# A change to a kernel

A Trainium2 kernel in raw Bass. Each change is traced through the code before it is run; then its result is given, and at the end why.

## The inputs

From the reference program:

~~~python
kernel_name = 'mk_perceiver_d1_seqx_r4_8da7d9'
~~~

The reference program's inputs, by name, type and shape:

~~~text
x: float32 [2, 256, 512]
ctx_512: float32 [2, 4096, 128]
L0_xattn_Wq: float32 [2048, 512]
L0_xattn_w_kc_q: float32 [16, 128, 384]
L0_xattn_w_kc_kv: float32 [16, 128, 128]
L0_xattn_W_qr: float32 [16, 384, 64]
L0_xattn_W_kr: float32 [16, 128, 64]
L0_xattn_Wo: float32 [512, 2048]
L0_attn_Wq: float32 [512, 512]
L0_attn_Wk: float32 [512, 512]
L0_attn_Wv: float32 [512, 512]
L0_attn_Wo: float32 [512, 512]
L0_ffn_wq_gate: int32 [1408, 512]
L0_ffn_s_gate: float32 [1408]
L0_ffn_wq_up: int32 [1408, 512]
L0_ffn_s_up: float32 [1408]
L0_ffn_wq_down: int32 [512, 1408]
L0_ffn_s_down: float32 [512]
~~~

## The kernel

This version passes the check below. Parts that the changes do not touch are left out, as marked.

~~~python
from contextlib import ExitStack
import numpy as np
import concourse.bass as bass
from concourse import mybir
F32 = mybir.dt.float32
F32R = mybir.dt.float32r
F16 = mybir.dt.float16
BF16 = mybir.dt.bfloat16
I32 = mybir.dt.int32
ALU = mybir.AluOpType
ACT = mybir.ActivationFunctionType
AX_X = mybir.AxisListType.X
P = 128
B, S, D = 2, 256, 512
NT = B * S // P
DC = D // P
H = 16
L = 4096
DCQ, R = 384, 64
QC = DCQ // P
CHUNK = 1024
NCH = L // CHUNK
HALF = 512
LB = L // P
TPH = S // P
NSTEP = NCH * TPH
PIECE = 512
NP = L // PIECE
HID = 1408
HC = HID // P
DK = D // H
NG = P // 8
EPS = 1e-5
ZERO_POINT = 128.0
PSCALE = 2.0 ** 14
EXP_BITS = 0x7F800000
EXP_ONE = 1 << 23
AHEAD = 9
# ... lines 39 to 44 stand in the diff
WO_COL = 1 + 2 * H
ROPE_TURNS = (1, 0, 2)
ROPE_STEPS = 9
NQT = B * H * TPH
def build(nc, x, ctx_kv, wq_t, w_kcq, w_qr, w_kr, w_kckv, wo_t, cos_q, sin_q, cos_k, sin_k,
          w_mix, w_gu, w_dn, s_gu, s_dn, out):
    with ExitStack() as stack:
        def sem(name):
            return stack.enter_context(nc.semaphore(name))
        def sb(st, name, shape, dt=F32):
            return st.enter_context(nc.sbuf_tensor(name, shape, dt))
        ps_s = stack.enter_context(nc.psum_tensor("ps_s", [P, 4, HALF], F32))
        ps_t = stack.enter_context(nc.psum_tensor("ps_t", [P, 2, HALF], F32))
        ps_o = stack.enter_context(nc.psum_tensor("ps_o", [P, 2, HALF], F32))
        ident = sb(stack, "ident", [P, P])
        rstd = sb(stack, "rstd", [P, NT])
# ... lines 61 to 67 left out
        with ExitStack() as st:
            ctx16 = sb(st, "ctx16", [P, NQT, 2, P], F16)
            wo16 = sb(st, "wo16", [P, H, 2, D], F16)
        arena = sb(stack, "arena", [P, 2 * H * B * S])
        qctx = arena[:, 0:H * B * S]
        wo_abs = arena[:, H * B * S:2 * H * B * S]
        with ExitStack() as st:
            hT = sb(st, "hT", [P, 2, HC * S], F32R)
        with ExitStack() as st:
            wmix_lo = sb(st, "wmix_lo", [P, 3 * DC * D], F32R)
        with ExitStack() as st:
            kn = sb(st, "kn", [P, B, NP, 2, PIECE], F16)
        kvr = sb(stack, "kvr", [P, B, L])
# ... lines 81 to 84 left out
        with ExitStack() as keys:
            kt0 = sb(keys, "kt0", [P, NP, 2, PIECE], F16)
            kn_raw = sb(keys, "kn_raw", [P, PIECE])
            period = kn_raw[:, 0:P]
            ones = sb(keys, "ones", [P, P])
            kmax = sb(keys, "kmax", [P, NP + 1])
            qsum = sb(keys, "qsum", [P, 2 * H])
            bound = sb(keys, "bound", [P, WO_COL + 1])
            power = sb(keys, "power", [P, 4, WO_COL + 1], I32)
            kscale = power[:, 2, 0:1].bitcast(F32)
            kunscale = power[:, 3, 0:1].bitcast(F32)
            wscale = power[:, 2, WO_COL:WO_COL + 1].bitcast(F32)
            wunscale = power[:, 3, WO_COL:WO_COL + 1].bitcast(F32)
            unscale = sb(keys, "unscale", [P, H])
            against = sb(keys, "against", [P, H])
            with ExitStack() as once:
                x_in1 = sb(once, "x_in1", [P, NT, D])
# ... lines 102 to 104 left out
            kt1 = sb(keys, "kt1", [P, NP, 2, PIECE], F16)
            with ExitStack() as st:
                cs_k = sb(st, "cs_k", [P, 2, 2, PIECE])
                krot = sb(st, "krot", [P, B, PIECE])
# ... lines 109 to 114 left out
                wot_s = sb(st, "wot_s", [P, 2, D])
# ... lines 116 to 124 left out
                xn = qcos[:, :, :, :].rearrange("p i c s -> p (i c s)")[:, 0:NT * D]\
                    .rearrange("p (t d) -> p t d", d=D)
            with ExitStack() as st:
                nmax = sb(st, "nmax", [P, 2, NCH])
                nrow = sb(st, "nrow", [P, 2, 1])
                rsum = sb(st, "rsum", [P, 2, NCH])
# ... lines 131 to 143 left out
        xres = sb(stack, "xres", [P, NT, D])
        late = sb(stack, "late", [P, H, P])
        with ExitStack() as st:
            wdn_raw = sb(st, "wdn_raw", [P, HC, D], I32)
        with ExitStack() as st:
            wdn = sb(st, "wdn", [P, HC, D], F32R)
            yn = sb(st, "yn", [P, 2, D])
            nT_hi = sb(st, "nT_hi", [P, DC, TPH, P], F32R)
            nT_lo = sb(st, "nT_lo", [P, DC, TPH, P], F32R)
            wmix_hi = sb(st, "wmix_hi", [P, 3 * DC * D], F32R)
# ... lines 154 to 165 left out
        wmix = kvr[:, :, :].rearrange("p b c -> p (b c)")
# ... lines 167 to 197 left out
        qsum_ok = sem("qsum_ok")
        wsum_ok = sem("wsum_ok")
        bound_mm = sem("bound_mm")
        bound_ok = sem("bound_ok")
        power_ok = sem("power_ok")
        krope = sem("krope")
        kt_in = [sem(f"kt_in{c}") for c in range(NCH)]
        kt_next = sem("kt_next")
        knh_done = sem("knh_done")
        kn_done = sem("kn_done")
        s_done = sem("s_done")
        m_done = sem("m_done")
        exp_done = sem("exp_done")
        pt_in = [sem(f"pt_in{i}") for i in range(TURNED)]
        hi_done = sem("hi_done")
        lo_done = sem("lo_done")
        pv_done = sem("pv_done")
        nrow_done = sem("nrow_done")
        pair_ok = sem("pair_ok")
        lsum_ok = sem("lsum_ok")
        lrec_ok = sem("lrec_ok")
# ... lines 219 to 226 stand in the diff
        q_ready = sem("q_ready")
        wmix_in = [sem(f"wmix_in{m}") for m in range(4)]
        wdn_in = sem("wdn_in")
        wgu_in = [sem(f"wgu_in{j}") for j in range(HC)]
        full = sem("full")
        out_full = sem("out_full")
        out_free = sem("out_free")
        wmixh_ok = sem("wmixh_ok")
        wmixl_ok = sem("wmixl_ok")
        vh_ok = sem("vh_ok")
        act_free = sem("act_free")
        dve_free = sem("dve_free")
        res_ok = sem("res_ok")
        part_ok = sem("part_ok")
        yn_ok = sem("yn_ok")
# ... lines 242 to 247 left out
        nh_ok = sem("nh_ok")
        hid_ok = sem("hid_ok")
        hh_ok = sem("hh_ok")
        h_ok = sem("h_ok")
        dsc_ok = sem("dsc_ok")
        y_ok = sem("y_ok")
        y_out = sem("y_out")
        block = stack.enter_context(nc.Block())
        x_v = x.rearrange("b (u p) d -> p (b u) d", p=P)
        out_v = out.rearrange("b (u p) d -> p (b u) d", p=P)
        kv_v = ctx_kv.rearrange("b (p c) d -> p b (c d)", c=LB)
        def slot(k):
            i = k % RING
            return ps_t[:, :, :] if i == 0 else ps_s[:, 2 * i - 2:2 * i, :]
        def flat(banks):
# ... lines 263 to 268 stand in the diff
            return p_both[:, n % RING, 1, :]
        def bank(item):
            i = TAIL.index(item) % BANKS
            return ps_s[:, i, :] if i < 4 else ps_t[:, i - 4, :] if i < 6 else ps_o[:, 0, :]
        def out_bank(t):
            return bank(("c", t)) if t < 3 else ps_o[:, 1, :]
        def mixed_of(t, j, a):
            u = t % 2
            return bank(("o", t, j))[u * DK:(u + 1) * DK, :]\
                .rearrange("p (g h a s) -> p g h a s", g=4, h=4, a=4)[:, :, :, a, :]
        def mixed_to(t, j, a):
            dst = mixT[a * DK:(a + 1) * DK, 4 * (t % 2):4 * (t % 2) + 4, j * 32:(j + 1) * 32]
            return dst.rearrange("p h (g s) -> p g h s", g=4)
        def of_head(item, a, u):
            return bank(item)[a * DK:(a + 1) * DK, :].rearrange("p (h u g s) -> p h u g s", h=2, u=TPH, s=8)[:, :, u]
        def by_head(dst, n, a, u):
            return dst[u * DK:(u + 1) * DK].rearrange("p g (h a s) -> p h a g s", a=4, s=8)[:, 2 * n:2 * n + 2, a]
        KN_DONE = B * NP
        NCHUNK = NQT * NCH
        T0 = 4 * H
        @block.sync
        def _(sp):
# ... lines 291 to 296 left out
            def load_rest(h, i):
                for dst, src in ((wkckv_s, w_kckv), (wot_s, wo_t)):
                    sp.dma_start(dst[:, i, :],
                                 src[bass.ds(h, 1), :, :].rearrange("h p n -> p (h n)")).then_inc(wrest_in[i], 16)
            def load_turn(p, i):
                for m, src in ((0, cos_k), (1, sin_k)):
                    sp.dma_start(cs_k[:, i, m, :], src[:, bass.ds(p * PIECE, PIECE)]).then_inc(cs_in[i], 16)
                cols = slice(p * PIECE, (p + 1) * PIECE)
                sp.dma_start(kvr[:, :, cols], kv_v[:, :, cols]).then_inc(cs_in[i], 16)
# ... lines 306 to 330 left out
            for h in range(H - 2):
                refill(h, h % 2)
                if h < NP - 2:
# ... lines 334 to 347 left out
            def turn_keys(b, p, done):
                sp.wait_ge(kn_done, b * NP + p + 1)
                sp.dma_start(kt[b][:, p].rearrange("d a (c l) -> d (a c) l", l=P),
                             kn[:, b, p].rearrange("l a k -> l (a k)"), transpose=True).then_inc(done, 16)
            for p in range(NP):
                turn_keys(0, p, kt_in[p // 2])
            def turn_contexts(p):
                sp.wait_ge(ctx_done, 2 * (p + 1))
# ... lines 356 to 358 left out
            def load_mix(m):
                cols = slice(m * DC * D, (m + 1) * DC * D)
                sp.dma_start(wmix[:, cols], w_mix[:, cols]).then_inc(wmix_in[m], 16)
            for n in range(NCHUNK):
                turn_exponents(n)
                if n % 8 == 2 and 1 <= n // 8 <= NP:
# ... lines 365 to 369 left out
            sp.wait_ge(pv_done, NCHUNK)
# ... lines 371 to 389 left out
        def _(pool):
# ... lines 391 to 406 left out
            def norm_root(norm):
# ... lines 408 to 410 left out
                nc.gpsimd.tensor_scalar(nmr[:, t:t + 1], mv[:, t, 0:1], rstd[:, t:t + 1], -1.0,
                                        ALU.mult, ALU.mult).then_inc(nmr_ok, 1)
            inverse_root(0, NT, 1)
            def kv_rope(p, i, k):
                pool.wait_ge(cs_in[i], 48 * k)
                kv = kvr[:, :, bass.ds(p * PIECE, PIECE)]
                halves = kv.rearrange("p b (k a d) -> p b k a d", a=2, d=P // 2)
                rot = krot[:, :, :].rearrange("p b (k a d) -> p b k a d", a=2, d=P // 2)
                sn = cs_k[:, i, 1, :].rearrange("p (k a d) -> p k a d", a=2, d=P // 2)
                for a in range(2):
                    nc.gpsimd.tensor_tensor(rot[:, :, :, a, :], halves[:, :, :, 1 - a, :],
                                            sn[:, :, a, :].unsqueeze(1).to_broadcast([P, B, PIECE // P, P // 2]),
                                            ALU.mult).then_inc(krope, 1)
                pool.drain()
                nc.gpsimd.tensor_tensor(kv, kv, cs_k[:, i, 0, :].unsqueeze(1).to_broadcast([P, B, PIECE]),
                                        ALU.mult).then_inc(krope, 1)
                pool.drain()
                nc.gpsimd.tensor_tensor(kv, kv, krot[:, :, :], ALU.add).then_inc(krope, 1)
                pool.drain()
# ... lines 430 to 443 stand in the diff
                i, h = t % 3, t // TPH % H
                nc.gpsimd.tensor_tensor(q_raw[:, :], qctx[:, t * P:(t + 1) * P],
                                        power[:, 2, 1 + h:2 + h].bitcast(F32).to_broadcast([P, P]),
                                        ALU.mult).then_inc(q_scaled, 1)
                pool.drain()
                if t >= 3:
                    pool.wait_ge(s_done, NCH * (t - 2))
                nc.gpsimd.tensor_copy(q_hi[:, i, :], q_raw[:, :]).then_inc(qh_done, 1)
                pool.drain()
                nc.gpsimd.tensor_tensor(q_lo[:, i, :], q_raw[:, :], q_hi[:, i, :], ALU.subtract).then_inc(q_ready, 1)
                pool.drain()
            def row_sum(t):
                i = t % 2
                pool.wait_ge(exp_done, NCH * (t + 1))
                nc.gpsimd.tensor_tensor(pair_sum[:, :], rsum[:, i, 0:2], rsum[:, i, 2:4], ALU.add).then_inc(pair_ok, 1)
                pool.wait_ge(pair_ok, t + 1)
                nc.gpsimd.tensor_scalar(lsum[:, i, :], pair_sum[:, 0:1], pair_sum[:, 1:2], PSCALE, ALU.add,
                                        ALU.mult).then_inc(lsum_ok, 1)
                pool.wait_ge(lsum_ok, t + 1)
# ... lines 463 to 496 stand in the diff
        @block.scalar
        def _(act):
            act.dma_start(x_in1[:, 2:4, :], x_v[:, 2:4, :]).then_inc(x_in[1], 16)
            act.wait_ge(mask_mm, 1)
            nc.scalar.copy(mask[:, :], ps_o[:, 0, 0:P]).then_inc(mask_ok, 1)
            def round_wq(i, k):
                act.wait_ge(wq_in[i], 16 * k)
                nc.scalar.copy(wq_hi[:, i, :, :], wq_s[:, i, :, :]).then_inc(wqh_ok, 1)
            def take_qhk(h, i):
                act.wait_ge(a_done, h + 1)
                nc.scalar.copy(qhk[:, i, :], ps_t[:, 0, :]).then_inc(qhk_ok, 1)
            def take_d(h):
                act.wait_ge(d_done, h + 1)
                nc.scalar.copy(wo_abs[:, h * D:(h + 1) * D], ps_o[:, 1, :]).then_inc(d_ok, 1)
            def take_qr(p):
                act.wait_ge(r_done, p + 1)
                nc.scalar.copy(qr_s[:, :], ps_o[:, 0, :] if p == H // 2 - 1 else ps_t[:, 1, :]).then_inc(qr_ok, 1)
            def take_qabs(p):
                act.wait_ge(c_done, 2 * p + 2)
                for h in (2 * p, 2 * p + 1):
                    last = p == H // 2 - 1
                    src = ps_o[:, 1 if last else 0, :] if h % 2 == 0 else ps_o[:, 0, :] if last else ps_s[:, 3, :]
                    dst = qctx.rearrange("p (b c) -> p b c", b=B)[:, :, h * S:(h + 1) * S]
# ... lines 520 to 527 stand in the diff
                    src = qctx.rearrange("p (b c) -> p b c", b=B)[:, :, h * S:(h + 1) * S]
                    nc.scalar.activation(q_size[:, :].rearrange("p (b s) -> p b s", b=B), src, ACT.Abs,
# ... lines 530 to 536 stand in the diff
                    nc.scalar.activation(q_size[:, :], wo_abs[:, h * D:(h + 1) * D], ACT.Abs,
# ... lines 538 to 544 stand in the diff
                act.wait_ge(xnT_mm, c + 1)
                nc.scalar.copy(xnT_hi[:, c, :], ps_s[:, c, :]).then_inc(xnTh_ok, 1)
            take_d(0)
            round_wq(1, 1)
            take_qhk(0, 0)
            take_qhk(1, 1)
            round_wq(0, 2)
            take_qhk(2, 0)
            take_d(1)
            for p in range(H // 2 - 1):
                round_wq(1, p + 2)
                take_qhk(2 * p + 3, 1)
                if p:
                    size_queries(p - 1)
                take_d(2 * p + 2)
                take_qr(p)
                if p == 4:
                    take_bound(0, 0, 1)
                if p == 6:
                    take_bound(1, 1, 1 + SOON)
                if 2 * p + 4 < H:
                    round_wq(0, p + 3)
# ... lines 567 to 577 stand in the diff
                    act.wait_ge(pt_in[(n - RING) % TURNED], 16 * ((n - RING) // TURNED + 1))
                act.wait_ge(exp_done, n + 1)
                nc.scalar.mul(p_hi(n), prob[:, n % 2, :], PSCALE).then_inc(hi_done, 1)
            def exponents(n):
                i, c, t = n // NCH % 2, n % NCH, n // NCH
                act.wait_ge(nrow_done, t + 1)
                if c == 0 and t >= 2:
                    act.wait_ge(pair_ok, t - 1)
                if n >= 2:
# ... lines 587 to 592 stand in the diff
                p = t // TPH
                if p >= 2:
                    act.wait_ge(ctx_in[p % 2], 16 * (p // 2))
                nc.scalar.mul(c_both[:, p % 2, t % TPH, 0, :], ps_o[:, t % 2, 0:P],
                              lrec[:, t % 2, :]).then_inc(ctx_half, 1)
# ... lines 598 to 608 stand in the diff
            take_context(NQT - 1)
            def normalise(norm):
                k, t = NORMS.index(norm), norm[1]
                act.wait_ge(nmr_ok, k + 1)
                before = [FULL[m] for m in NORMS[:k] if m[1] % 2 == t % 2]
                if before:
                    act.wait_ge(full, max(before))
                nc.scalar.activation(yn[:, t % 2, :], xres[:, t, :], ACT.Identity, bias=nmr[:, t:t + 1],
                                     scale=rstd[:, t:t + 1]).then_inc(yn_ok, 1)
            def take(item, dst):
                act.wait_ge(full, FULL[item])
                nc.scalar.copy(dst, bank(item)).then_inc(act_free, 1)
            def heads(name, p, n, dst):
                act.wait_ge(full, FULL[name, p, n])
                for u in range(TPH):
                    for a in range(4):
                        last = nc.scalar.copy(by_head(dst, n, a, u), of_head((name, p, n), a, u))
                last.then_inc(act_free, 1)
            def half_values(p, n):
                act.wait_ge(full, FULL["v", p, n])
                for u in range(TPH):
                    for a in range(2):
                        last = nc.scalar.copy(by_head(vT, n, a, u), of_head(("v", p, n), a, u))
                last.then_inc(vh_ok, 1)
            def split_mix(m):
                act.wait_ge(wmix_in[m], 16)
                cols = slice(m * DC * D, (m + 1) * DC * D)
                nc.scalar.copy(wmix_hi[:, cols], wmix[:, cols]).then_inc(wmixh_ok, 1)
            def values(t):
                take(("vt", t), vtok[:, t % 2, :, :].rearrange("p g d -> p (g d)"))
            def mixed(t, j):
                act.wait_ge(full, FULL["o", t, j])
                for a in range(4):
                    last = nc.scalar.copy(mixed_to(t, j, a), mixed_of(t, j, a))
                last.then_inc(act_free, 1)
            def norm_columns(norm):
                t = norm[1]
                act.wait_ge(full, FULL[norm])
                nc.scalar.copy(nT_hi[:, :, t % 2, :],
                               bank(norm).rearrange("p (c s) -> p c s", c=DC)).then_inc(nh_ok, 1)
            def shift_gu(j):
                n = 2 * DC * P
                act.wait_ge(wgu_in[j], 16)
                cols = slice(j * n, (j + 1) * n)
                nc.scalar.activation(wgu[:, cols], wgu_raw[:, cols], ACT.Copy, bias=-ZERO_POINT, scale=1.0).then_inc(wgu_ok, 1)
            def shift_down(k):
# ... lines 655 to 657 left out
                n = HC * D // 4
                cols = slice(k * n, (k + 1) * n)
                nc.scalar.activation(w[:, cols], raw[:, cols], ACT.Copy, bias=-ZERO_POINT, scale=1.0).then_inc(wdn_ok, 1)
            def silu_gate(p, j):
# ... lines 662 to 665 left out
                nc.scalar.activation(gact[:, n % 2, :], bank(("gu", p, j))[:, 0:S], ACT.Silu,
                                     scale=sgu[:, j, 0:1]).then_inc(gact_ok, 1)
            def round_hidden(p, j):
# ... lines 669 to 672 left out
                nc.scalar.copy(hT_hi[:, j * S:(j + 1) * S], hid[:, n % 2, :]).then_inc(hh_ok, 1)
# ... lines 674 to 727 left out
        def _(dve):
# ... lines 729 to 736 left out
            def wq_low(h, i):
                dve.wait_ge(wqh_ok, h + 1)
                nc.vector.tensor_tensor(wq_lo[:, i, :, :], wq_s[:, i, :, :], wq_hi[:, i, :, :].bitcast(F32),
                                        ALU.subtract).then_inc(wq_ok, 1)
            wq_low(0, 0)
            dve.wait_ge(rstd_ok, 1)
            for t in range(NT):
                nc.vector.tensor_scalar(xn[:, t, :], x_in1[:, t, :], mv[:, t, 0:1], rstd[:, t:t + 1],
                                        ALU.subtract, ALU.mult).then_inc(xn_ok, 1)
            def q_rope(h):
# ... lines 747 to 751 left out
                def by_sine(src, p0, p1):
                    dst = (1, 0, 2)[src]
                    sn = sinq[p1, dst, :]
                    return nc.vector.tensor_tensor(r[p0, dst, :, :], q[p1, src, :, :],
                                                   sn.unsqueeze(1).to_broadcast([sn.shape[0], B, S]), ALU.mult)
                def by_cosine(c):
                    nc.vector.tensor_tensor(q[:, c], q[:, c], cosq[:, c, :].unsqueeze(1).to_broadcast([P, B, S]),
                                            ALU.mult).then_inc(rope, 1)
# ... lines 760 to 780 left out
            def largest_key(p):
                dve.wait_ge(krope, 4 * (p + 1))
                nc.vector.tensor_reduce(kmax[:, bass.ds(p, 1)], kvr[:, :, bass.ds(p * PIECE, PIECE)],
                                        mybir.AxisListType.XY, ALU.max,
                                        apply_absolute_value=True).then_inc(kmax_ok, 1)
            for c in range(DC):
                dve.wait_ge(xnTh_ok, c + 1)
                nc.vector.tensor_tensor(xnT_lo[:, c, :], ps_s[:, c, :], xnT_hi[:, c, :].bitcast(F32),
                                        ALU.subtract).then_inc(xnT_ok, 1)
# ... lines 790 to 792 left out
            for p in range(NP):
# ... lines 794 to 796 left out
            dve.wait_ge(kmax_ok, NP)
            nc.vector.tensor_reduce(kmax[:, NP:NP + 1], kmax[:, 0:NP], AX_X, ALU.max).then_inc(kmax_ok, 1)
            for h in range(NP + 2, NP + 4):
                wq_low(h, h % 2)
                q_rope(h - 1)
            def powers(k, c0, c1, done):
                dve.wait_ge(bound_ok, k + 1)
                nc.vector.tensor_scalar(power[:, 0, c0:c1], bound[:, c0:c1].bitcast(I32), EXP_BITS, None,
                                        ALU.bitwise_and).then_inc(power_ok, 1)
                dve.wait_ge(power_ok, done + 1)
                nc.vector.tensor_scalar(power[:, 1, c0:c1], power[:, 0, c0:c1], float(15 * EXP_ONE), -1.0, ALU.max,
                                        ALU.mult).then_inc(power_ok, 1)
                dve.wait_ge(power_ok, done + 2)
                nc.vector.tensor_scalar(power[:, 2, c0:c1], power[:, 1, c0:c1], float(268 * EXP_ONE), None,
                                        ALU.add).then_inc(power_ok, 1)
                nc.vector.tensor_scalar(power[:, 3, c0:c1], power[:, 1, c0:c1], -1.0, -float(14 * EXP_ONE), ALU.mult,
                                        ALU.add).then_inc(power_ok, 1)
            def back_to_scores(k, c0, c1, last, done):
                powers(k, c0, last, done)
                dve.wait_ge(power_ok, done + 4)
                heads = slice(c0 - 1, c1 - 1)
                nc.vector.tensor_scalar(unscale[:, heads], power[:, 3, c0:c1].bitcast(F32), kunscale, None,
                                        ALU.mult).then_inc(power_ok, 1)
                dve.wait_ge(power_ok, done + 5)
                nc.vector.tensor_scalar(against[:, heads], unscale[:, heads], -1.0, None, ALU.mult).then_inc(power_ok, 1)
            def largest_weights():
                dve.wait_ge(bound_ok, 3)
                nc.vector.tensor_reduce(bound[:, WO_COL:WO_COL + 1], bound[:, 1 + H:WO_COL], AX_X,
                                        ALU.max).then_inc(power_ok, 1)
                dve.wait_ge(power_ok, 4 + 6 + 1)
            powers(0, 0, 1, 0)
            for h in range(NP + 4, H):
                wq_low(h, h % 2)
                q_rope(h - 1)
            back_to_scores(1, 1, 1 + SOON, 1 + SOON, 4)
            q_rope(H - 1)
            def take_lo(n):
                dve.wait_ge(hi_done, n + 1)
                nc.vector.scalar_tensor_tensor(out=p_lo(n), in0=prob[:, n % 2, :], scalar=PSCALE,
                                               in1=p_hi(n), op0=ALU.mult, op1=ALU.subtract).then_inc(lo_done, 1)
            def chunk_maximum(n):
                dve.wait_ge(s_done, n + 1)
                i, c = n // NCH % 2, n % NCH
                if c == 0 and n >= 2 * NCH:
                    dve.wait_ge(nrow_done, n // NCH - 1)
                h = head_of(n)
                if n >= KEPT:
                    dve.wait_ge(exp_done, n - KEPT + 1)
                nc.vector.tensor_scalar(sized[:, n % KEPT, :], flat(slot(n)), against[:, h:h + 1], None, ALU.mult,
                                        ALU.min, accum_out=nmax[:, i, c:c + 1]).then_inc(m_done, 1)
            def row_maximum(t):
                dve.wait_ge(m_done, NCH * (t + 1))
# ... lines 849 to 854 stand in the diff
                nc.vector.scalar_tensor_tensor(out=c[:, 1, :], in0=ps_o[:, t % 2, 0:P], scalar=lrec[:, t % 2, :],
                                               in1=c[:, 0, :], op0=ALU.mult, op1=ALU.subtract).then_inc(ctx_done, 1)
            def layer_norm(norm):
                k = NORMS.index(norm)
                kind, t = norm
                if kind == "x":
                    dve.wait_ge(x_again[t], 16)
                    if t < 3:
                        dve.wait_ge(full, FULL["c", t])
                    else:
                        dve.wait_ge(out_full, 1)
                    nc.vector.scalar_tensor_tensor(out=xres[:, t, :], in0=out_bank(t), scalar=un_out[:, :],
                                                   in1=xres[:, t, :], op0=ALU.mult, op1=ALU.add).then_inc(out_free, 1)
                    dve.wait_ge(out_free, t + 1)
                else:
# ... lines 870 to 872 left out
                    dve.wait_ge(dve_free, FREE["mo", t])
                nc.vector.bn_stats(stats[:, t, :], xres[:, t, :]).then_inc(st_ln, 1)
                dve.wait_ge(st_ln, 2 * NT + 2 * k + 1)
                nc.vector.bn_aggr(mv[:, t, :], stats[:, t, :]).then_inc(st_ln, 1)
                dve.wait_ge(st_ln, 2 * NT + 2 * k + 2)
                nc.vector.tensor_scalar(mv[:, t, 1:2], mv[:, t, 1:2], EPS, None, ALU.add).then_inc(var_ok, 1)
            def look_ahead(n):
                chunk_maximum(n)
                if n % NCH == NCH - 1:
                    row_maximum(n // NCH)
            for n in range(FIRST):
                look_ahead(n)
            for n in range(NCHUNK):
                if n + FIRST < NCHUNK:
                    look_ahead(n + FIRST)
# ... lines 888 to 894 stand in the diff
            context_low(NQT - 2)
            context_low(NQT - 1)
            def keys_of_heads(p, n):
                dve.wait_ge(full, FULL["k", p, n])
                for u in range(TPH):
                    for a in range(4):
                        last = nc.vector.tensor_copy(by_head(kT, n, a, u), of_head(("k", p, n), a, u))
                last.then_inc(dve_free, 1)
            def half_values(p, n):
                dve.wait_ge(full, FULL["v", p, n])
                for u in range(TPH):
                    for a in range(2, 4):
                        if u == TPH - 1 and a == 3:
                            dve.wait_ge(vh_ok, 2 * p + n + 1)
                        last = nc.vector.tensor_copy(by_head(vT, n, a, u), of_head(("v", p, n), a, u))
# ... lines 910 to 915 left out
            def mix_low(m):
                dve.wait_ge(wmixh_ok, m + 1)
                cols = slice(m * DC * D, (m + 1) * DC * D)
                nc.vector.tensor_tensor(wmix_lo[:, cols], wmix[:, cols], wmix_hi[:, cols].bitcast(F32),
                                        ALU.subtract).then_inc(wmixl_ok, 1)
            def same_token(t, j):
# ... lines 922 to 924 left out
                nc.vector.tensor_tensor(same[:, t % 2, :, :], bank(("s", t, j)).rearrange("p (g s) -> p g s", g=4),
                                        mask[:, :].unsqueeze(1).to_broadcast([P, 4, P]), ALU.mult).then_inc(dve_free, 1)
            def norm_low(norm):
                t = norm[1]
                dve.wait_ge(nh_ok, NORM_TURNS.index(norm) + 1)
                nc.vector.tensor_tensor(nT_lo[:, :, t % 2, :], bank(norm).rearrange("p (c s) -> p c s", c=DC),
                                        nT_hi[:, :, t % 2, :].bitcast(F32), ALU.subtract).then_inc(dve_free, 1)
            def gate_up(p, j):
# ... lines 933 to 936 left out
                nc.vector.scalar_tensor_tensor(out=hid[:, n % 2, :], in0=bank(("gu", p, j))[:, S:2 * S],
                                               scalar=sgu[:, j, 1:2], in1=gact[:, n % 2, :], op0=ALU.mult,
                                               op1=ALU.mult).then_inc(dve_free, 1)
            def hidden_low(p, j):
                n = HC * p + j
                dve.wait_ge(hh_ok, n + 1)
                cols = slice(j * S, (j + 1) * S)
                nc.vector.tensor_tensor(hT_lo[:, cols], hid[:, n % 2, :], hT_hi[:, cols].bitcast(F32),
                                        ALU.subtract).then_inc(h_ok, 1)
            def finish(t):
# ... lines 947 to 949 left out
                nc.vector.tensor_tensor(dsc, bank(("down", t)), sdn, ALU.mult).then_inc(dve_free, 1)
# ... lines 951 to 1007 left out
        def _(pe):
            pe.wait_ge(const_ok, 5)
            pe.wait_ge(period_ok, 2)
            nc.tensor.matmul(ps_o[:, 0, 0:P], period, period, start=True, stop=True).then_inc(mask_mm, 1)
# ... lines 1012 to 1031 left out
            def value_weights(h):
# ... lines 1033 to 1035 left out
                nc.tensor.matmul(ps_o[:, 1, :], wkckv_s[:, h % 2, :], wot_s[:, h % 2, :],
                                 start=True, stop=True).then_inc(d_done, 1)
            def q_rotated(p):
# ... lines 1039 to 1045 left out
                o = ps_o[:, 0, :] if last_pair else ps_t[:, 1, :]
# ... lines 1047 to 1051 left out
            def q_absorbed(p):
# ... lines 1053 to 1060 left out
                if p in (4, 6):
                    pe.wait_ge(bound_ok, 1 if p == 4 else 2)
                for i in range(2):
                    o = ps_o[:, 1 if last_pair else 0, :] if i == 0 else ps_o[:, 0, :] if last_pair else ps_s[:, 3, :]
                    rows = slice(i * R, (i + 1) * R)
                    nc.tensor.matmul(o, wkr_s[rows, p % 2, :], qr_s[rows, :], start=True, stop=True).then_inc(c_done, 1)
            def add_up(o, parts):
                nc.tensor.matmul(o, ones[:, :], parts, start=True, stop=True).then_inc(bound_mm, 1)
# ... lines 1069 to 1081 left out
            for p in range(H // 2 - 1):
# ... lines 1083 to 1086 left out
                if p == 4:
                    pe.wait_ge(qabs_ok, 2 * p)
                    pe.wait_ge(kmax_ok, NP + 1)
                    add_up(ps_o[:, 0, 0:1], kmax[:, NP:NP + 1])
                if p == 6:
                    pe.wait_ge(qsum_ok, SOON)
                    add_up(ps_o[:, 0, 0:SOON], qsum[:, 0:SOON])
# ... lines 1094 to 1107 left out
            def scores(n):
                b, t, c = n // (NCHUNK // B), n // NCH, n % NCH
                free_slot(n)
                if c == 0:
                    pe.wait_ge(q_ready, t + 1)
                if t == 0:
                    pe.wait_ge(kt_in[c], 16 * 2)
                elif n == NCHUNK // B:
                    pe.wait_ge(kt_next, 16 * NP)
                for a in range(2):
                    o = slot(n)[:, a, :]
                    hi, lo = kt[b][:, 2 * c + a, 0, :], kt[b][:, 2 * c + a, 1, :]
                    nc.tensor.matmul(o, q_hi[:, t % 3, :], hi, start=True, stop=False)
                    nc.tensor.matmul(o, q_hi[:, t % 3, :], lo, start=False, stop=False)
                    last = nc.tensor.matmul(o, q_lo[:, t % 3, :], hi, start=False, stop=True)
                last.then_inc(s_done, 1)
            def weighed_keys(n):
                b, t, c = n // (NCHUNK // B), n // NCH, n % NCH
                if c == 0 and t >= 2:
                    pe.wait_ge(ctx_done, t - 1)
                if n < NCH:
                    pe.wait_ge(kn_done, 2 * (n + 1))
                elif n == NCHUNK // B:
                    pe.wait_ge(kn_done, KN_DONE)
                o = ps_o[:, t % 2, 0:P]
                pe.wait_ge(pt_in[n % TURNED], 16 * (n // TURNED + 1))
                pt_hi, pt_lo = pt_both[:, n % TURNED, 0], pt_both[:, n % TURNED, 1]
                per = PIECE // P
                for k in range(CHUNK // P):
                    p, keys = 2 * c + k // per, slice(k % per * P, (k % per + 1) * P)
                    nc.tensor.matmul(o, pt_hi[:, k, :], kn[:, b, p, 0, keys], start=(n % NCH + k == 0), stop=False)
                    nc.tensor.matmul(o, pt_hi[:, k, :], kn[:, b, p, 1, keys], start=False, stop=False)
                for k in range(CHUNK // P):
                    p, keys = 2 * c + k // per, slice(k % per * P, (k % per + 1) * P)
                    last = nc.tensor.matmul(o, pt_lo[:, k, :], kn[:, b, p, 0, keys], start=False,
                                            stop=(c == NCH - 1 and k == CHUNK // P - 1))
                last.then_inc(pv_done, 1)
            scores(0)
            scores(1)
            scores(2)
            q_rotated(H // 2 - 1)
            scores(3)
            q_absorbed(H // 2 - 1)
            for n in range(4, AHEAD):
                scores(n)
            pe.wait_ge(qabs_ok, H)
            def empty(item):
# ... lines 1155 to 1163 left out
                elif k == 6:
                    pe.wait_ge(ctx_done, NQT)
                else:
                    pe.wait_ge(m_done, NCHUNK)
                return bank(item)
            def context_head(t, h):
                if h == 0:
                    for i in range(2):
                        pe.wait_ge(ctx_in[i], 16 * (NQT // 8) * (t // TPH + 1))
                    if t < 3:
                        empty(("c", t))
                    else:
                        pe.wait_ge(ctx_done, NQT)
                    pe.wait_ge(wo_done, H)
                n = ctx_tile(t, h) // P
                o = out_bank(t)
                nc.tensor.matmul(o, ctx16[:, n, 0, :], wo16[:, h, 0, :], start=(h == 0), stop=False)
                nc.tensor.matmul(o, ctx16[:, n, 0, :], wo16[:, h, 1, :], start=False, stop=False)
                last = nc.tensor.matmul(o, ctx16[:, n, 1, :], wo16[:, h, 0, :], start=False, stop=(h == H - 1))
                if h == H - 1:
                    last.then_inc(full if t < 3 else out_full, 1)
# ... lines 1185 to 1197 stand in the diff
                            context_head(0, h)
            def turn(item, src):
                o = empty(item)
                for k in range(4):
                    last = nc.tensor.transpose(o[:, k * P:(k + 1) * P], src(k), ident[:, :])
                last.then_inc(full, 1)
            def turn_norm(kind, t):
                pe.wait_ge(yn_ok, NORMS.index((kind, t)) + 1)
                turn((kind, t), lambda c: yn[:, t % 2, c * P:(c + 1) * P])
            def mix_in(p, names):
                pe.wait_ge(dve_free, FREE["x", 2 * p + 1])
                for name in names:
                    m = "qkv".index(name)
                    pe.wait_ge(wmixl_ok, m + 1)
                    for n in range(2):
                        o = empty((name, p, n))
                        for i in range(2):
                            for c in range(DC):
                                w = (m * DC + c) * D + (2 * n + i) * P
                                cols = o[:, i * S:(i + 1) * S]
                                hi = nT_hi[:, c, :, :].rearrange("p u s -> p (u s)")
                                lo = nT_lo[:, c, :, :].rearrange("p u s -> p (u s)")
                                nc.tensor.matmul(cols, wmix_hi[:, w:w + P], hi, start=(c == 0), stop=False)
                                nc.tensor.matmul(cols, wmix_hi[:, w:w + P], lo, start=False, stop=False)
                                last = nc.tensor.matmul(cols, wmix_lo[:, w:w + P], hi, start=False,
# ... lines 1223 to 1256 left out
            def mix_out(t):
# ... lines 1258 to 1260 left out
                for c in range(DC):
                    last = nc.tensor.matmul(o, mixT[:, 4 * (t % 2) + c, :],
                                            wmix[:, (3 * DC + c) * D:(3 * DC + c + 1) * D],
# ... lines 1264 to 1374 left out
def kernel(x, ctx_512, L0_xattn_Wq, L0_xattn_w_kc_q, L0_xattn_w_kc_kv, L0_xattn_W_qr, L0_xattn_W_kr,
# ... lines 1376 to 1390 left out
    ins = {
# ... lines 1392 to 1399 left out
        "wo_t": np.asarray(L0_xattn_Wo).T.reshape(H, P, D),
# ... lines 1401 to 1404 left out
        "w_mix": np.concatenate([np.asarray(w).reshape(DC, P, D).transpose(1, 0, 2).reshape(P, DC * D)
                                 for w in (L0_attn_Wq, L0_attn_Wk, L0_attn_Wv, L0_attn_Wo)], axis=1),
        "w_gu": np.stack([gate, up]).transpose(2, 3, 0, 1, 4).reshape(P, HC * 2 * DC * P),
        "w_dn": np.asarray(L0_ffn_wq_down).T.reshape(HC, P, D).transpose(1, 0, 2).reshape(P, HC * D),
# ... lines 1409 to 1418 left out
    out = nc.dram_tensor("out_dram", [B, S, D], F32, kind="ExternalOutput").ap()
# ... lines 1420 to 1422 left out
~~~

## The check

Each version is built for the chip and then run in the instruction-level simulator with its race detector on. The run must end, and the outputs must be finite and agree with the reference within bounds. A version can fail by a data race, a semaphore race, a deadlock, NaN or inf, wrong values, a read of memory that it has not written, or a refusal by the build. The simulator fills memory that was never written with NaN and refuses most reads of bytes that still belong to an earlier tile. The race detector takes semaphore waits and drains, with what follows from them, as order. Queue order serves between TensorE's matmuls and transposes, except in the row-tile case below; on another engine it does not order a compute instruction's write after an earlier compute instruction's read, whatever the distance. It also counts as data races, when nothing orders them, two engines on one PSUM bank and 32-partition quadrant, reads included; two matmuls from different row tiles of one tiling mode into one bank and quadrant; and two Pool instructions in which different Q7 cores both read or both write the same 16 partitions, the cores being counted from each operand's start partition. A wait on an engine's compute instruction covers its earlier compute instructions. Most reads of SBUF or PSUM bytes last written under another tensor's name are refused, padding included.

## Change 1, to the kernel above

~~~diff
--- before.py
+++ after.py
@@ -39,6 +39,9 @@
 FIRST = 5
 KEPT = 6
 DRAIN = 8
+SPLIT_FROM, SPLIT_EVERY = 7, 8
+EARLY_SIZES = 4
+SPLITS = NP + H
 RING = 3
 TURNED = 4
 SOON = 12
@@ -219,8 +222,8 @@
         ctx_half = sem("ctx_half")
         ctx_done = sem("ctx_done")
         ctx_in = [sem(f"ctx_in{i}") for i in range(2)]
-        wo_sized = sem("wo_sized")
-        wo_half = sem("wo_half")
+        split_raw = sem("split_raw")
+        split_half = sem("split_half")
         wo_done = sem("wo_done")
         qh_done = sem("qh_done")
         q_scaled = sem("q_scaled")
@@ -263,6 +266,11 @@
             return banks.rearrange("p a c -> p (a c)")
         def head_of(n):
             return n // (NCH * TPH) % H
+        def split_place(k):
+            if k < NP:
+                return kvr[:, 1, k * PIECE:(k + 1) * PIECE], kn[:, 1, k, 0, :], kn[:, 1, k, 1, :], kscale
+            h = k - NP
+            return wo_abs[:, h * D:(h + 1) * D], wo16[:, h, 0, :], wo16[:, h, 1, :], wscale
         def p_hi(n):
             return p_both[:, n % RING, 0, :]
         def p_lo(n):
@@ -430,14 +438,14 @@
             with pool.Fori(0, NP // 2) as pair:
                 kv_rope(2 * pair, 0, pair + 1)
                 kv_rope(2 * pair + 1, 1, pair + 1)
-            def split_keys(b, p):
+            def split_keys(p):
                 cols = slice(p * PIECE, (p + 1) * PIECE)
-                nc.gpsimd.tensor_tensor(kn_raw[:, :], kvr[:, b, cols], kscale.to_broadcast([P, PIECE]),
+                nc.gpsimd.tensor_tensor(kn_raw[:, :], kvr[:, 0, cols], kscale.to_broadcast([P, PIECE]),
                                         ALU.mult).then_inc(knh_done, 1)
                 pool.drain()
-                nc.gpsimd.tensor_copy(kn[:, b, p, 0, :], kn_raw[:, :]).then_inc(knh_done, 1)
+                nc.gpsimd.tensor_copy(kn[:, 0, p, 0, :], kn_raw[:, :]).then_inc(knh_done, 1)
                 pool.drain()
-                nc.gpsimd.tensor_tensor(kn[:, b, p, 1, :], kn_raw[:, :], kn[:, b, p, 0, :],
+                nc.gpsimd.tensor_tensor(kn[:, 0, p, 1, :], kn_raw[:, :], kn[:, 0, p, 0, :],
                                         ALU.subtract).then_inc(kn_done, 1)
                 pool.drain()
             def split_query(t):
@@ -463,34 +471,21 @@
                 if t >= 2:
                     pool.wait_ge(ctx_done, t - 1)
                 nc.gpsimd.tensor_tensor(lrec[:, i, :], lsum[:, i, :], minus[:, :], ALU.pow).then_inc(lrec_ok, 1)
-            def split_weights(h):
-                nc.gpsimd.tensor_tensor(kn_raw[:, :], wo_abs[:, h * D:(h + 1) * D], wscale.to_broadcast([P, D]),
-                                        ALU.mult).then_inc(wo_sized, 1)
-                pool.drain()
-                nc.gpsimd.tensor_copy(wo16[:, h, 0, :], kn_raw[:, :]).then_inc(wo_half, 1)
-                pool.drain()
-                nc.gpsimd.tensor_tensor(wo16[:, h, 1, :], kn_raw[:, :], wo16[:, h, 0, :],
-                                        ALU.subtract).then_inc(wo_done, 1)
-                pool.drain()
             pool.wait_ge(power_ok, 4)
             pool.wait_ge(mask_mm, 1)
             for p in range(NP):
-                split_keys(0, p)
+                split_keys(p)
             pool.wait_ge(power_ok, 4 + 6)
             pool.wait_ge(d_done, H)
             for t in range(3):
                 split_query(t)
             for t in range(NQT):
-                if t == NCH:
+                if t == 3 * NCH:
                     pool.wait_ge(power_ok, 4 + 6 + 8)
                     pool.wait_ge(qabs_ok, H)
                 if t + 3 < NQT:
                     split_query(t + 3)
                 row_sum(t)
-                if t % 2 and t // 2 < NP:
-                    split_keys(1, t // 2)
-                if 2 * NP <= t < 2 * NP + H:
-                    split_weights(t - 2 * NP)
             norm_root(("x", 0))
             for norm in NORMS[1:]:
                 norm_root(norm)
@@ -520,8 +515,8 @@
                     nc.scalar.copy(dst, src.rearrange("p (b s) -> p b s", b=B)).then_inc(qabs_ok, 1)
             def size_queries(p):
                 act.wait_ge(qabs_ok, 2 * p + 2)
-                if p:
-                    act.wait_ge(wsum_ok, 2 * p)
+                if p == H // 2 - 2:
+                    act.wait_ge(wsum_ok, 2 * EARLY_SIZES)
                 for h in (2 * p, 2 * p + 1):
                     if h:
                         act.wait_ge(qsum_ok, h)
@@ -530,7 +525,7 @@
                                          accum_out=qsum[:, h:h + 1]).then_inc(qsum_ok, 1)
             def size_weights(p):
                 act.wait_ge(d_ok, 2 * p + 2)
-                act.wait_ge(qsum_ok, 2 * p + 2)
+                act.wait_ge(qsum_ok, H - 4 if p < EARLY_SIZES else H)
                 for h in (2 * p, 2 * p + 1):
                     if h:
                         act.wait_ge(wsum_ok, h)
@@ -538,7 +533,7 @@
                                          accum_out=qsum[:, H + h:H + h + 1]).then_inc(wsum_ok, 1)
             def take_bound(k, c0, c1):
                 act.wait_ge(bound_mm, k + 1)
-                src = ps_o[:, 0 if k < 2 else 1, 0:c1 - c0]
+                src = ps_o[:, 0, 0:c1 - c0] if k < 2 else ps_o[:, 1, 2 * P:2 * P + c1 - c0]
                 nc.scalar.copy(bound[:, c0:c1], src).then_inc(bound_ok, 1)
             round_wq(0, 1)
             for c in range(DC):
@@ -567,11 +562,9 @@
                     take_qhk(2 * p + 4, 0)
                 take_d(2 * p + 3)
                 take_qabs(p)
-                if p:
-                    size_weights(p - 1)
-            size_queries(H // 2 - 2)
             take_qr(H // 2 - 1)
-            size_weights(H // 2 - 2)
+            for p in range(EARLY_SIZES):
+                size_weights(p)
             take_qabs(H // 2 - 1)
             def take_hi(n):
                 if n >= RING:
@@ -587,6 +580,20 @@
                     act.wait_ge(lo_done, n - 1)
                 nc.scalar.activation(prob[:, n % 2, :], sized[:, n % KEPT, :], ACT.Exp, bias=nrow[:, i, :],
                                      scale=-1.0, accum_out=rsum[:, i, c:c + 1]).then_inc(exp_done, 1)
+            def scale_up(k):
+                if k:
+                    act.wait_ge(kn_done, NP + min(k, NP))
+                    if k > NP:
+                        act.wait_ge(wo_done, k - NP)
+                else:
+                    act.wait_ge(kn_done, NP)
+                if k == NP:
+                    act.wait_ge(power_ok, 4 + 6 + 8)
+                src, _, _, scale = split_place(k)
+                nc.scalar.mul(kn_raw[:, :], src, scale).then_inc(split_raw, 1)
+            def high_half(k):
+                act.wait_ge(split_raw, k + 1)
+                nc.scalar.copy(split_place(k)[1], kn_raw[:, :]).then_inc(split_half, 1)
             def take_context(t):
                 act.wait_ge(pv_done, NCH * (t + 1))
                 act.wait_ge(lrec_ok, t + 1)
@@ -598,11 +605,17 @@
             for n in range(NCHUNK):
                 exponents(n)
                 take_hi(n)
-                if n == 2:
-                    size_queries(H // 2 - 1)
-                    size_weights(H // 2 - 1)
-                if n == 5:
+                if n in (2, 4):
+                    size_queries(H // 2 - 3 + n // 2)
+                if 6 <= n < 6 + 2 * (H // 2 - EARLY_SIZES) and n % 2 == 0:
+                    size_weights(EARLY_SIZES + (n - 6) // 2)
+                if n == 5 * NCH + 3:
                     take_bound(2, 1 + SOON, WO_COL)
+                k = (n - SPLIT_FROM) // SPLIT_EVERY
+                if 0 <= k < SPLITS and (n - SPLIT_FROM) % SPLIT_EVERY == 0:
+                    scale_up(k)
+                if 0 <= k < SPLITS and (n - SPLIT_FROM) % SPLIT_EVERY == 1:
+                    high_half(k)
                 if n % NCH == 0 and n >= 2 * NCH:
                     take_context(n // NCH - 2)
             take_context(NQT - 2)
@@ -849,6 +862,11 @@
                 if t >= 2:
                     dve.wait_ge(exp_done, NCH * (t - 1))
                 nc.vector.tensor_reduce(nrow[:, t % 2, :], nmax[:, t % 2, :], AX_X, ALU.min).then_inc(nrow_done, 1)
+            def low_half(k):
+                dve.wait_ge(split_half, k + 1)
+                _, hi, lo, _ = split_place(k)
+                nc.vector.tensor_tensor(lo, kn_raw[:, :], hi, ALU.subtract)\
+                  .then_inc(kn_done if k < NP else wo_done, 1)
             def context_low(t):
                 dve.wait_ge(ctx_half, t + 1)
                 c = c_both[:, t // TPH % 2, t % TPH]
@@ -888,7 +906,10 @@
                 if n % NCH == 1 and n >= 2 * NCH:
                     context_low(n // NCH - 2)
                 take_lo(n)
-                if n == 7:
+                k = (n - SPLIT_FROM) // SPLIT_EVERY
+                if 0 <= k < SPLITS and (n - SPLIT_FROM) % SPLIT_EVERY == 2:
+                    low_half(k)
+                if n == 6 * NCH + 1:
                     largest_weights()
                     back_to_scores(2, 1 + SOON, 1 + H, WO_COL + 1, 4 + 6 + 1)
                     nc.vector.tensor_scalar(un_out[:, :], wunscale, kunscale, None, ALU.mult).then_inc(power_ok, 1)
@@ -1185,13 +1206,11 @@
             for n in range(NCHUNK):
                 if n + AHEAD < NCHUNK:
                     scores(n + AHEAD)
-                if n == NCH:
-                    pe.wait_ge(bound_ok, 3)
                 weighed_keys(n)
-                if n == 1:
+                if n == 4 * NCH + 1:
                     pe.wait_ge(qsum_ok, H)
                     pe.wait_ge(wsum_ok, H)
-                    add_up(ps_o[:, 1, 0:WO_COL - 1 - SOON], qsum[:, SOON:2 * H])
+                    add_up(ps_o[:, 1, 2 * P:2 * P + WO_COL - 1 - SOON], qsum[:, SOON:2 * H])
                 if n >= NCHUNK - DRAIN:
                     for h in range(H):
                         if h * DRAIN // H == n - (NCHUNK - DRAIN):
~~~

### Trace

1. Hunks in order.
 - Constants: SPLIT_FROM 7, SPLIT_EVERY 8, EARLY_SIZES 4, SPLITS = 8 + 16 = 24.
 - Semaphores wo_sized and wo_half become split_raw and split_half.
 - split_place(k) gives kvr/kn batch 1 slices for k < 8, then wo_abs/wo16 slices.
 - Pool: split_keys is limited to batch 0, split_weights is removed, and the power_ok wait moves from t == 4 to t == 12.
 - Scalar: size_queries and size_weights get new waits and places. take_bound(2) reads ps_o bank 1 at columns 256 onward, at n == 23. scale_up and high_half are added.
 - Vector: low_half is added; largest_weights moves from n == 7 to n == 25.
 - Tensor: `pe.wait_ge(bound_ok, 3)` at n == NCH is removed; the third add_up moves from n == 1 to n == 17 and to ps_o[:, 1, 256:276].

2. Size counters. The scalar loop over p = 0..6 runs size_queries(0..5), so qsum_ok reaches 12. size_weights(0..3) waits `H - 4` = 12 and brings wsum_ok to 8. At n = 2, size_queries(8-3+1 = 6) waits wsum_ok 8; at n = 4, size_queries(7) runs, and qsum_ok is 16. At n = 6, 8, 10, 12, size_weights(4..7) waits qsum_ok 16, and wsum_ok reaches 16. Is the scratch q_size rewritten unordered? Each h waits for the previous count, and the switches wait for 12, 8 and 16. Those waits order the writes.

3. Column counts. The third sum takes qsum[:, 12:32], 20 columns, and WO_COL - 1 - SOON = 33 - 1 - 12 = 20. take_bound(2, 13, 33) copies 20. The columns 256:276 stay inside one 512-column bank, so the shapes agree.

4. power_ok. powers(0) gives 4, back_to_scores(1) gives 10, largest_weights 11, back_to_scores(2) 17, un_out 18. scale_up(8) at n = 71 waits 18, which Vector reaches at n = 25. Head 12 is first needed at chunk 96, looked ahead at n = 91, and split_query of head 12 is t = 24. Pool now waits at t = 12, before split_query(15). Does that stall Vector before n = 25? Vector there needs row sums only up to about t = 4 and scores up to chunk 30, t = 7; those queries were split earlier. No cycle appears.

5. kn_done has two producers now. Pool makes counts 1..8. low_half(0) waits split_half 1, which follows scale_up(0), which waited kn_done 8. So Vector's increments follow all of Pool's; no count can be met by a mixture. wo_done is Vector's alone. SP at n = 10 presumably turns batch-1 piece 0 (the lines are left out); low_half(0) sits at Vector n = 9, so the count 9 can be there.

6. kn_raw reuse. scale_up(k) at n = 7 + 8k waits kn_done 8 + k (or wo_done k - 8), which is raised by low_half(k-1), the last reader. high_half waits split_raw k + 1, so the same-engine read is covered. low_half waits split_half k + 1, which covers the earlier split_raw too. wo16[:, h] and wo_abs head h each hold 2 KiB, and the arena appears to reuse the space; the full read of wo_abs into kn_raw is awaited before wo16 is written. kscale is visible through Pool's power_ok 4 wait followed by kn_done 8. The [P, 1] scale is legal for an activation according to the Trainium skill's ScalarE page.

7. The new add_up's bank. At PE n = 17, weighed_keys(17) has t = 4 and uses ps_o bank 0. Then `add_up(ps_o[:, 1, 2 * P:...` writes bank 1 on all 128 partitions. Bank 1 last held t = 3, finished at n = 15. Who still reads it? take_context(3) is issued by Scalar at n = 20 (20 // 4 - 2 = 3) and reads `ps_o[:, t % 2, 0:P]` with t % 2 = 1; context_low(3) follows on Vector at n = 21. Does the PE wait for these before add_up? Its ctx_done wait for t = 5 stands in weighed_keys(20), `pe.wait_ge(ctx_done, t - 1)` = 4, three iterations after add_up. At n = 17 the printed waits are pt_in for chunk 17, qsum_ok 16 and wsum_ok 16. The size counts are met by Scalar n = 12.

8. Could scores(26), issued before weighed_keys(17), carry the order through free_slot? Its lines are left out, but a ring of three slots at most asks for chunk 23's maximum. Vector issues that at iteration 18, and it waits exp_done 23 - 6 + 1 = 18, Scalar's n = 17. Neither reaches take_context(3) at Scalar n = 20. In the other direction, take_context(3) waits pv_done 16 (chunk 15) and lrec_ok 4, and take_hi(20) waits pt_in for chunk 17. None of these waits for add_up, which raises only bound_mm, first waited at Scalar n = 23. So the Scalar read and the PE write of bank 1 are unordered.

9. The columns differ, 0:128 against 256:276. Does that save it? The Trainium skill's PSUM page says a collision goes by bank and 32-partition quadrant, with disjoint columns colliding as well. The check counts it likewise.

10. The read by take_bound(2). With `pe.wait_ge(bound_ok, 3)` gone, weighed_keys(20..23), t = 5, writes ps_o bank 1 columns 0:128. Scalar's copy of bank 1 at n = 23 waits only bound_mm 3, raised at PE n = 17. PE's weighed_keys(20) waits ctx_done 4 and pt_in of chunk 20, supplied before Scalar n = 23. take_hi(23) itself waits, besides Scalar's own exp_done 24, only the transposition of chunk 20. So chunks 20 to 23 and the copy are unordered as well: a second conflict on the same bank.

11. Values. add_up's start=True clears the bits of bank 1, but t = 3 is closed and t = 5 starts anew, so no partial sum is lost; the bytes do not overlap.

12. Weighing. The split pipeline, counters and deadlock suspicions close. What remains is bank 1 of ps_o: add_up at n = 17 against take_context(3) and context_low(3), then take_bound(2) against weighed_keys(20..23). Both hold on every schedule for a detector that follows waits, since no wait joins them. The forecast is a data race by PSUM bank conflict.

Verdict before the run: it fails with a data race (chance of passing: 6 in 100).

### Result

The version failed with a data race.

~~~text
PsumBankConflict: PSUM bank conflict (core 0): PE WRITE(ps_o) and the earlier Activation READ(ps_o) both use PSUM bank 7, partitions 0-31, and nothing orders them: the earlier instruction is Activation instruction #162 and engine PE is only synchronized with Activation instructions through #155.
Prior Instruction I-2541 : ACT Activation wait:S[lrec_ok]>=4 out=[dt.float16@c_both_set+768:[[1024, 128], [1, 128]]] in=[dt.float32@ps_o_set+512:[[1024, 128], [1, 128]], 0, dt.float32@lrec_set+1:[[2, 128], [1, 1]], 0] func=ActivationFunctionType.Identity  update:S[ctx_half]++1
Current Instruction I-8338 :  PE Matmult wait:S[wsum_ok]>=16 out=[dt.float32@ps_o_set+768:[[1024, 128], [1, 20]]] in=[dt.float32@qsum_set+12:[[32, 128], [1, 20]], dt.float32@ones_set:[[128, 128], [1, 128]]] start_tensor_calc=True stop_tensor_calc=True tile_size=(128, 128) tile_position=(0, 0)  update:S[bound_mm]++1
~~~

## Trying a fix

Step 7 found it: Activation #162, with `lrec_ok` >= 4, is `take_context(3)`; the PE write is `add_up` at n = 17, in bank 7, `ps_o` bank 1. Step 10's second conflict needs the same cure: `ctx_done` 4 before the sum and `bound_ok` 3 before `weighed_keys(20)`.

~~~diff
--- before.py
+++ after.py
@@ -1207,9 +1207,11 @@
                 if n + AHEAD < NCHUNK:
                     scores(n + AHEAD)
-                weighed_keys(n)
-                if n == 4 * NCH + 1:
+                if n == 5 * NCH:
+                    pe.wait_ge(ctx_done, 4)
                     pe.wait_ge(qsum_ok, H)
                     pe.wait_ge(wsum_ok, H)
                     add_up(ps_o[:, 1, 2 * P:2 * P + WO_COL - 1 - SOON], qsum[:, SOON:2 * H])
+                    pe.wait_ge(bound_ok, 3)
+                weighed_keys(n)
                 if n >= NCHUNK - DRAIN:
                     for h in range(H):
~~~

`ctx_done` 4 follows both readers of tile 3, and `bound_ok` 3 follows the copy, so bank 1 has one user at a time. The new risk is a cycle: PE now waits at n = 20 for Scalar's n = 23. That needs exponent chunk 23, `lo_done` 22 and chunk 20 transposed, fed by scores already issued; the left-out SP waits likely ask for no later product. A hidden fault in the new split remains possible, but passing is likelier. Chance of passing: 84 in 100.

The patched version passed the check.

The pass confirms that both waits together leave no conflict and that the feared cycle does not occur; it was not run on a chip. The patch cures the fault. It gives up an overlap: `weighed_keys(20)` is held until Scalar's copy at n = 23. The split across Scalar and Vector stays. The `bound_ok` wait was not tested alone, and the forecast guessed at left-out SP waits.

## Why change 1 failed

The rule that decides the case stands in the check and on the Trainium skill's PSUM page: a conflict goes by bank and 32-partition quadrant, so disjoint columns do not help. In the kernel before the change, `add_up` at n = 1 preceded bank 1's first context tile, and `bound_ok` 3 was awaited at n = 4.

A chip is exposed too: that page measures collisions that return wrong data with an error. Whether the two accesses meet in time in this program was not tried on a chip.

The trace in hindsight. The forecast was right. Steps 7 and 9 decided it, and both hold: the one names the unordered read, the other supplies the bank rule. The second conflict, in step 10, follows from the printed lines, provided that `free_slot` and `turn_exponents`, left out, add no order there, but was never reported by a run; the patched version lacks it, because `bound_ok` 3 is awaited before `weighed_keys(20)`. `context_low(3)` as a further reader was likewise not reported. Step 8 rested on `free_slot`, left out; the message settles that it gave no order. Step 5 guessed at the left-out body under SP's n = 10 test, and step 6 at the arena's reuse; the failing run settles neither, though the patched version's pass supports the split pipeline, which it keeps unchanged.

To carry over. When a matmul into a shared PSUM bank is moved, find the last access of each other engine to the same 32-partition quadrants of that bank and the wait ahead of the matmul that covers it, then the wait that holds the next write until the new result is read. Unused columns of the bank give no protection.
